# A change to a kernel

A Trainium2 kernel in raw Bass. Each change is traced through the code before it is run; then its result is given, and at the end why.

## The inputs

From the reference program:

~~~python
kernel_name = 'mk_decoder_preln_d1_seqx_r8_7b2801'
~~~

The reference program's inputs, by name, type and shape:

~~~text
x: float32 [128, 64, 128]
ctx_1024: float32 [128, 64, 128]
L0_attn_Wq: float32 [128, 128]
L0_attn_Wk: float32 [8, 128]
L0_attn_Wv: float32 [8, 128]
L0_xattn_Wi0: float32 [512, 256]
L0_xattn_Wh0: float32 [512, 128]
L0_xattn_bi0: float32 [512]
L0_xattn_bh0: float32 [512]
L0_xattn_Wi1: float32 [512, 128]
L0_xattn_Wh1: float32 [512, 128]
L0_xattn_bi1: float32 [512]
L0_xattn_bh1: float32 [512]
L0_xattn_Wq: float32 [128, 128]
L0_xattn_Wo: float32 [128, 256]
L0_xattn_bo: float32 [128]
L0_ffn_router_W: float32 [128, 8]
L0_ffn_router_b: float32 [8]
L0_ffn_W1: float32 [8, 128, 512]
L0_ffn_b1: float32 [8, 512]
L0_ffn_W2: float32 [8, 512, 128]
L0_ffn_b2: float32 [8, 128]
~~~

## The kernel

This version passes the check below. Parts that the changes do not touch are left out, as marked.

~~~python
from contextlib import ExitStack
import concourse.bass as bass
from concourse import mybir
F32 = mybir.dt.float32
F16 = mybir.dt.float16
BF16 = mybir.dt.bfloat16
I32 = mybir.dt.int32
U32 = mybir.dt.uint32
ALU = mybir.AluOpType
ACT = mybir.ActivationFunctionType
AX = mybir.AxisListType
P = 128
B, T, D = 128, 64, 128
NPAIR = B // 2
NH, DK = 16, 8
HG = 4
EPS = 1e-5
GB = B // 2
GP = GB // 2
NE, FF = 8, 512
FC = FF // P
WIDE = 512 // GP
PAD = (WIDE - 4) // 2
NSPLIT = 24
S = 4096.0
NT = B * T // P + NE
WX0, WA0, WH0, WI1, WH1 = 0, 4, 8, 12, 16
def wait(eng, semaphore, value):
    if not (isinstance(value, int) and value <= 0):
        eng.wait_ge(semaphore, value)
def decoder_kernel(nc, x, ctxT, wqT, wkT, wvT, wi0T, wh0T, bi0, bh0, wi1T, wh1T, bi1, bh1,
                   xwq, woT, bo, rw, rb, w1, b1, w2, b2, out):
    x1_dram = nc.dram_tensor("x1_scratch", [B, T, D], F32, kind="Internal").ap()
    xs_dram = nc.dram_tensor("sorted_x", [NT * P, D], F32, kind="Internal").ap()
    ys_dram = nc.dram_tensor("sorted_y", [NT * P, D], F32, kind="Internal").ap()
    with ExitStack() as persist:
        block_sems = []
        def sem(name):
            block_sems.append(nc.alloc_semaphore(name=name))
            return block_sems[-1]
        def clear_semaphores():
            nc.clear_and_free_semaphores(block_sems)
            nc.all_engine_barrier()
            block_sems.clear()
        def sbp(name, shape, dt=F32):
            return persist.enter_context(nc.sbuf_tensor(name, shape, dt))
# ... lines 47 to 49 left out
        X = sbp("X", [P, NPAIR * D])
        Xp = X[:, :].rearrange("p (n d) -> p n d", d=D)
        XA = X[:, :].rearrange("p (t b) -> p t b", b=B)
        s_const = sem("s_const")
        recurrence_ctx = ExitStack()
        def sbr(name, shape, dt=F32):
            return recurrence_ctx.enter_context(nc.sbuf_tensor(name, shape, dt))
        KH = sbr("KH", [P, 2, B * T], F16)
        VH = sbr("VH", [P, 2, NPAIR, D], F16)
        XT = sbr("XT", [P, 2, T, B], F16)
        WL = sbr("WL", [P, 20, 2, P], F16)
        WO2 = sbr("WO2", [P, 2, P], F16)
        BL = sbr("BL", [P, 2, 4 * P], BF16)
        onesb = sbr("onesb", [P, GB], BF16)
        II = sbr("II", [P, 64])
# ... lines 65 to 73 left out
        with ExitStack() as c1:
            def sb(name, shape, dt=F32):
                return c1.enter_context(nc.sbuf_tensor(name, shape, dt))
            def ps(name, shape, dt=F32):
                return c1.enter_context(nc.psum_tensor(name, shape, dt))
            CT = XT[:, :, :, :].rearrange("p a t b -> p (a t b)").bitcast(F32)
# ... lines 80 to 116 left out
            with nc.Block() as block:
                @block.sync
                def _(sync):
                    sync.dma_start(CT, ctxT).then_inc(s_ctx, 16)
                    sync.dma_start(xwq_sb[:, :], xwq).then_inc(s_wo, 16)
                    sync.dma_start(wo_sb[:, :, :], woT.rearrange("(a p) n -> p a n", a=2)).then_inc(s_wo, 16)
                    sync.dma_start(wq_sb[:, :], wqT).then_inc(s_wo, 16)
                    sync.dma_start(wk_sb[:, :], wkT).then_inc(s_wo, 16)
                    sync.dma_start(wv_sb[:, :], wvT).then_inc(s_wo, 16)
                    sync.dma_start(bo_sb[:, :], bo.rearrange("(p a) -> p a", a=1)).then_inc(s_wo, 16)
                    sync.dma_start(Xp, x.rearrange("(n two) t d -> (two t) n d", two=2)).then_inc(s_x, 16)
                    sync.wait_ge(s_x, 16)
                @block.scalar
                def _(act):
# ... lines 131 to 140 left out
                    for blk in range(20):
                        col = (S0 if blk < 12 else S1) + (8 if blk % 4 == 2 else 0)
                        nc.scalar.activation(WL[:, blk, 0, :], wl32[:, blk * P:(blk + 1) * P], ACT.Copy,
                                             scale=sc[:, col:col + 1]).then_inc(a_w, 1)
                    nc.scalar.activation(WO2[:, 0, :], wo_sb[:, 1, :], ACT.Copy,
                                         scale=sc[:, SV:SV + 1]).then_inc(a_w, 1)
                    for c in range(16):
                        act.wait_ge(p_k, c + 1)
                        nc.scalar.activation(KH[:, 0, c * 512:(c + 1) * 512], psA[:, c % 2, :], ACT.Copy,
                                             scale=sc[:, SK:SK + 1]).then_inc(a_k, 1)
                        act.wait_ge(p_v, c + 1)
                        nc.scalar.activation(VH[:, 0, 4 * c:4 * c + 4, :],
                                             psV[:, c % 2, :].rearrange("p (n d) -> p n d", d=D), ACT.Copy,
                                             scale=sc[:, SV:SV + 1]).then_inc(a_v, 1)
                @block.gpsimd
# ... lines 156 to 216 left out
                    def step(ins):
                        nonlocal n
                        n += 1
                        ins.then_inc(v_sc, 1)
                        dve.wait_ge(v_sc, n)
                    step(nc.vector.tensor_scalar(gm[:, :], psS[:, 128:136], 1e-12, 1e12, ALU.max, ALU.min))
                    step(nc.vector.tensor_scalar(pw[:, :].bitcast(I32), gm[:, :].bitcast(I32), 0x7F800000, None,
                                                 ALU.bitwise_and))
                    step(nc.vector.tensor_scalar(tmp[:, 0:2], pw[:, 0:2], 2.0 ** -13, None, ALU.mult))
                    step(nc.vector.scalar_tensor_tensor(tmp[:, 2:3], pw[:, 4:5], 2.0 ** -6, pw[:, 2:3],
                                                        ALU.mult, ALU.mult))
                    step(nc.vector.tensor_scalar(tmp[:, 4:5], pw[:, 4:5], 2.0 ** -8, 2.0 ** -6, ALU.max, ALU.mult))
                    step(nc.vector.tensor_tensor(tmp[:, 3:4], tmp[:, 4:5], pw[:, 3:4], ALU.mult))
                    step(nc.vector.reciprocal(sc[:, 0:4], tmp[:, 0:4]))
                    step(nc.vector.tensor_scalar(sc[:, 4:6], tmp[:, 0:2], 0.5 / S, None, ALU.mult))
                    step(nc.vector.tensor_scalar(sc[:, 6:8], tmp[:, 2:4], 1.0 / S, None, ALU.mult))
                    nc.vector.tensor_scalar(sc[:, 8:10], sc[:, 0:2], 2.0, None, ALU.mult).then_inc(v_scale, 1)
                    dve.wait_ge(s_const, 9)
                    nc.vector.tensor_reduce(pm[:, :], ident[:, :].rearrange("p (h k) -> p h k", h=2), AX.X,
                                            ALU.add).then_inc(v_pm, 1)
                    dve.wait_ge(v_pm, 1)
                    nc.vector.tensor_scalar(
                        smask[:, :].rearrange("p (n h k) -> p n h k", h=2, k=2),
                        pm[:, :].unsqueeze(1).unsqueeze(3).broadcast_to([P, GP, 2, 2]),
                        sc[:, IK:IK + 1], None, ALU.mult).then_inc(v_b, 1)
                    nc.vector.tensor_reduce(par[:, 0:1], ident[0:64, 0:64:2], AX.X, ALU.add).then_inc(v_b, 1)
                    nc.vector.tensor_reduce(par[:, 1:2], ident[0:64, 1:64:2], AX.X, ALU.add).then_inc(v_b, 1)
                    dve.wait_ge(v_b, 3)
                    nc.vector.tensor_scalar(pmask[:, :, :], par[:, :].unsqueeze(2).broadcast_to([64, 2, 64]),
                                            S, None, ALU.mult).then_inc(v_b, 1)
                    dve.wait_ge(s_b, 16 * 12)
                    dve.wait_ge(v_scale, 1)
                    n2 = 4
                    def step2(ins):
                        nonlocal n2
                        n2 += 1
                        ins.then_inc(v_b, 1)
                        dve.wait_ge(v_b, n2)
                    for layer in range(2):
                        step2(nc.vector.tensor_tensor(bw[:, :], bb[:, 2 * layer, :], bb[:, 2 * layer + 1, :], ALU.add))
                        step2(nc.vector.tensor_scalar(bw[:, :], bw[:, :], sc[:, layer:layer + 1], S, ALU.mult, ALU.mult))
                        step2(nc.vector.tensor_scalar(bw[:, 2 * P:3 * P], bw[:, 2 * P:3 * P], 2.0, None, ALU.mult))
                        for k in range(3):
                            step2(nc.vector.tensor_copy(bhi[:, :], bw[:, :]))
                            if k == 0:
                                step2(nc.vector.tensor_scalar(BL[:, layer, :], bhi[:, :], rowm[:, 0:1], None, ALU.mult))
                            else:
                                step2(nc.vector.scalar_tensor_tensor(BL[:, layer, :], bhi[:, :], rowm[:, k:k + 1],
                                                                     BL[:, layer, :], ALU.mult, ALU.add))
                            step2(nc.vector.tensor_tensor(bw[:, :], bw[:, :], bhi[:, :], ALU.subtract))
                    for blk in range(20):
                        col = (S0 if blk < 12 else S1) + (8 if blk % 4 == 2 else 0)
                        dve.wait_ge(a_w, blk + 1)
                        nc.vector.scalar_tensor_tensor(WL[:, blk, 1, :], wl32[:, blk * P:(blk + 1) * P],
                                                       sc[:, col:col + 1], WL[:, blk, 0, :],
                                                       ALU.mult, ALU.subtract).then_inc(v_w, 1)
                    dve.wait_ge(a_w, 21)
                    nc.vector.scalar_tensor_tensor(WO2[:, 1, :], wo_sb[:, 1, :], sc[:, SV:SV + 1], WO2[:, 0, :],
                                                   ALU.mult, ALU.subtract).then_inc(v_w, 1)
                    for c in range(16):
                        dve.wait_ge(a_k, c + 1)
                        nc.vector.scalar_tensor_tensor(KH[:, 1, c * 512:(c + 1) * 512], psA[:, c % 2, :],
                                                       sc[:, SK:SK + 1], KH[:, 0, c * 512:(c + 1) * 512],
                                                       ALU.mult, ALU.subtract).then_inc(v_k, 1)
                        dve.wait_ge(a_v, c + 1)
                        nc.vector.scalar_tensor_tensor(
                            VH[:, 1, 4 * c:4 * c + 4, :].rearrange("p n d -> p (n d)"), psV[:, c % 2, :],
                            sc[:, SV:SV + 1], VH[:, 0, 4 * c:4 * c + 4, :].rearrange("p n d -> p (n d)"),
                            ALU.mult, ALU.subtract).then_inc(v_v, 1)
        clear_semaphores()
        with ExitStack() as c2:
            def sb(name, shape, dt=F32):
                return c2.enter_context(nc.sbuf_tensor(name, shape, dt))
            def ps(name, shape, dt=F32):
                return c2.enter_context(nc.psum_tensor(name, shape, dt))
            QA = 4
            DOWN = 2.0 ** -18
            wrep = sb("wrep", [P, QA + 1, HG, 4, DK])
            wst = sb("wst", [P, 2, QA + 1, P], F16)
            wvs = sb("wvs", [P, 2, DK], F16)
            m4 = sb("m4", [P, 4])
            lo = sb("lo", [P, 2])
            s2 = sb("s2", [P, 8])
            pmv = sb("pmv", [P, 2])
            ob = sb("ob", [P, 2, 2, DK])
            st6 = sb("st6", [P, NPAIR, 6])
            mv = sb("mv", [P, NPAIR, 2])
            sd = sb("sd", [P, NPAIR])
            rs = sb("rs", [P, NPAIR])
            xn = sb("xn", [P, 2, D])
            xh = sb("xh", [P, 2, 2, P], F16)
            hq = sb("hq", [P, 512], F16)
            hk = sb("hk", [P, P], F16)
            QS = sb("QS", [P, 2, 512], F16)
            KS = sb("KS", [P, 2, P], F16)
            VB = sb("VB", [P, 2, 2, 2, DK])
            pmx = sb("pmx", [P, 2, NH])
            pr = sb("pr", [P, 2, NH, 64])
            prT = sb("prT", [P, 8, P])
            pv = sb("pv", [P, 512])
            rden = sb("rden", [P, NH])
            yv = sb("yv", [P, NH, DK])
            psSc = ps("psSc", [P, 4, 512])
            psQ = ps("psQ", [P, 512])
            psK = ps("psK", [P, 512])
            psT = ps("psT", [P, 2, 512])
            v_c = sem("v_c")
            v_s2 = sem("v_s2")
            a_w2 = sem("a_w2")
            v_w2 = sem("v_w2")
            v_st = sem("v_st")
            a_sd = sem("a_sd")
            v_rs = sem("v_rs")
            v_xn = sem("v_xn")
            p_xt = sem("p_xt")
            a_xh = sem("a_xh")
            v_xl = sem("v_xl")
            p_q = sem("p_q")
            a_hq = sem("a_hq")
            v_qs = sem("v_qs")
            v_vb = sem("v_vb")
            p_s = sem("p_s")
            v_m = sem("v_m")
            v_sub = sem("v_sub")
            a_ex = sem("a_ex")
            p_pt = sem("p_pt")
            a_pt = sem("a_pt")
            p_o = sem("p_o")
            a_o = sem("a_o")
            p_ot = sem("p_ot")
            v_rd = sem("v_rd")
            v_y = sem("v_y")
            v_x1 = sem("v_x1")
            def has(n):
                return not isinstance(n, int) or 0 <= n < NPAIR
            def run_steps(eng, step):
                for i in range(-3, 2):
                    step(i, i % 2)
                with eng.Fori(2, NPAIR - 5, 2) as i:
                    step(i, 0)
                    step(i + 1, 1)
                for i in range(NPAIR - 4, NPAIR + 1):
                    step(i, i % 2)
            with nc.Block() as block:
                @block.tensor
                def _(pe):
                    pe.wait_ge(v_c, 5)
                    pe.wait_ge(v_w2, QA + 2)
                    def split3(out, w, x, first=0):
                        for k, (a, b) in enumerate(((0, 0), (1, 0), (0, 1))):
                            mm = nc.tensor.matmul(out, w(a), x(b), start=(k == 0), stop=(k == 2))
                        return mm
                    def scores(n, u):
                        for a in range(QA):
                            for b in range(2):
                                for g in range(4):
                                    mm = nc.tensor.matmul(
                                        psSc[64 * b:64 * b + 64, g, 64 * a:64 * a + 64],
                                        QS[32 * g:32 * g + 32, u, a * P + 64 * b:a * P + 64 * b + 64],
                                        KS[32 * g:32 * g + 32, u, 64 * b:64 * b + 64],
                                        start=True, stop=True)
                        return mm
                    def step(i, u):
                        if has(i + 2):
                            n = i + 2
                            pe.wait_ge(v_xn, n + 1)
                            wait(pe, v_qs, n)
                            wait(pe, v_vb, n - 1)
                            nc.tensor.transpose(psK[:, 0:P], xn[:, u, :], ident[:, :]).then_inc(p_xt, 1)
                        if has(i + 1):
                            n = i + 1
                            pe.wait_ge(v_qs, n + 1)
                            wait(pe, v_sub, n)
                            scores(n, 1 - u).then_inc(p_s, 1)
                        if has(i - 1):
                            n = i - 1
                            pe.wait_ge(a_o, n + 1)
                            wait(pe, v_y, 2 * n)
                            for k in range(4):
                                c0 = 256 + k % 2 * P
                                mm = nc.tensor.transpose(psSc[:, k // 2, c0:c0 + P], pv[:, k * P:(k + 1) * P], ident[:, :])
                            mm.then_inc(p_ot, 1)
                        if has(i):
                            pe.wait_ge(a_ex, i + 1)
                            for hp in range(8):
                                mm = nc.tensor.transpose(psT[:, hp // 4, (hp % 4) * P:(hp % 4 + 1) * P],
                                                         pr[:, u, 2 * hp:2 * hp + 2, :].rearrange("p h k -> p (h k)"),
                                                         ident[:, :])
                                if hp % 4 == 3:
                                    mm.then_inc(p_pt, 1)
                        if has(i + 2):
                            n = i + 2
                            pe.wait_ge(a_xh, n + 1)
                            pe.wait_ge(v_xl, n + 1)
                            for a in range(QA):
                                split3(psQ[:, a * P:(a + 1) * P], lambda k: wst[:, k, a, :], lambda k: xh[:, u, k, :])
                            mm = split3(psK[:, P:2 * P], lambda k: wst[:, k, QA, :], lambda k: xh[:, u, k, :])
                        if has(i + 1):
                            wait(pe, v_vb, i + 1)
                            for b in range(2):
                                for h in range(2):
                                    mm = split3(psK[64 * h:64 * h + 64, 2 * P + DK * b:2 * P + DK * (b + 1)],
                                                lambda k: xh[:, 1 - u, k, 64 * b:64 * b + 64], lambda k: wvs[:, k, :])
                        if has(i + 2) or has(i + 1):
                            mm.then_inc(p_q, 1)
                        if has(i):
                            pe.wait_ge(v_vb, i + 1)
                            for half in range(2):
                                pe.wait_ge(a_pt, 2 * i + half + 1)
                                for w, c0 in ((VB[:, u, :, :, :], 0), (ob[:, :, :, :], 256)):
                                    for j in range(4):
                                        mm = nc.tensor.matmul(psT[32 * j:32 * j + 32, 0, c0 + half * P:c0 + (half + 1) * P],
                                                              w.rearrange("p a b d -> p (a b d)"), prT[:, 4 * half + j, :],
                                                              start=True, stop=True)
                            mm.then_inc(p_o, 1)
                    run_steps(pe, step)
                @block.scalar
                def _(act):
                    act.wait_ge(v_st, 2 * NPAIR + 1)
                    nc.scalar.activation(sd[:, :], sd[:, :], ACT.Sqrt).then_inc(a_sd, 1)
                    act.wait_ge(v_s2, 6)
                    act.wait_ge(v_c, 5)
                    for a in range(QA + 1):
                        nc.scalar.activation(wst[:, 0, a, :], wrep[:, a, :, :, :].rearrange("p g r d -> p (g r d)"), ACT.Copy,
                                             scale=s2[:, a // QA:a // QA + 1]).then_inc(a_w2, 1)
                    nc.scalar.activation(wvs[:, 0, :], wv_sb[:, :], ACT.Copy, scale=s2[:, 2:3]).then_inc(a_w2, 1)
                    def step(i, u):
                        if has(i - 1):
                            n = i - 1
                            act.wait_ge(p_o, n + 1)
                            wait(act, p_ot, n)
                            nc.scalar.activation(pv[:, :], psT[:, 0, :], ACT.Copy).then_inc(a_o, 1)
                        if has(i + 2):
                            n = i + 2
                            act.wait_ge(p_xt, n + 1)
                            nc.scalar.activation(xh[:, u, 0, :], psK[:, 0:P], ACT.Copy, scale=S).then_inc(a_xh, 1)
                        if has(i):
                            wait(act, p_o, i)
                            for k in range(2):
                                act.wait_ge(p_pt, 2 * i + k + 1)
                                nc.scalar.activation(prT[:, 4 * k:4 * k + 4, :].rearrange("p n t -> p (n t)"),
                                                     psT[:, k, :], ACT.Copy).then_inc(a_pt, 1)
                        if has(i + 2):
                            n = i + 2
                            act.wait_ge(p_q, n + 1)
                            wait(act, v_qs, n)
                            nc.scalar.activation(hq[:, :], psQ[:, :], ACT.Copy, scale=lo[:, 0:1]).then_inc(a_hq, 1)
                            nc.scalar.activation(hk[:, :], psK[:, P:2 * P], ACT.Copy, scale=lo[:, 1:2]).then_inc(a_hq, 1)
                        if has(i + 1):
                            act.wait_ge(v_sub, i + 2)
                            pn = pr[:, 1 - u, :, :].rearrange("p h k -> p (h k)")
                            nc.scalar.activation(pn, pn, ACT.Exp, scale=s2[:, 3:4]).then_inc(a_ex, 1)
                    run_steps(act, step)
                @block.vector
                def _(dve):
                    nc.vector.tensor_copy(
                        wrep[:, 0:QA, :, :, :].rearrange("p a g r d -> p (a g) r d"),
                        wq_sb[:, :].rearrange("p (h d) -> p h d", d=DK).unsqueeze(2).broadcast_to([P, NH, 4, DK])).then_inc(v_c, 1)
                    nc.vector.tensor_copy(
                        wrep[:, QA, :, :, :].rearrange("p g r d -> p (g r) d"),
                        wk_sb[:, :].unsqueeze(1).broadcast_to([P, 16, DK])).then_inc(v_c, 1)
                    nc.vector.tensor_reduce(m4[:, :], ident[:, :].rearrange("p (g r d) -> p r g d", g=4, r=4),
                                            AX.XY, ALU.add).then_inc(v_c, 1)
                    for b in range(2):
                        nc.vector.tensor_copy(ob[:, b, :, :], pm[:, :].unsqueeze(2).broadcast_to([P, 2, DK])).then_inc(v_c, 1)
                    dve.wait_ge(v_c, 5)
                    nc.vector.tensor_scalar(s2[:, 5:8], pw[:, 5:8], 2.0 ** -13, None, ALU.mult).then_inc(v_s2, 1)
                    dve.wait_ge(v_s2, 1)
                    nc.vector.reciprocal(s2[:, 0:3], s2[:, 5:8]).then_inc(v_s2, 1)
                    nc.vector.scalar_tensor_tensor(s2[:, 3:4], pw[:, 5:6], 2.0 ** -14 * DK ** -0.5, pw[:, 6:7],
                                                   ALU.mult, ALU.mult).then_inc(v_s2, 1)
                    nc.vector.tensor_scalar(s2[:, 4:5], pw[:, 7:8], 2.0 ** -13 / S, None, ALU.mult).then_inc(v_s2, 1)
                    dve.wait_ge(v_s2, 4)
                    nc.vector.tensor_scalar(pmv[:, :], pm[:, :], s2[:, 4:5], None, ALU.mult).then_inc(v_s2, 1)
                    nc.vector.tensor_tensor(lo[:, 0:1], m4[:, 2:3], m4[:, 3:4], ALU.add).then_inc(v_c, 1)
                    nc.vector.tensor_tensor(lo[:, 1:2], m4[:, 1:2], m4[:, 3:4], ALU.add).then_inc(v_c, 1)
                    dve.wait_ge(v_c, 7)
                    nc.vector.tensor_scalar(lo[:, :], lo[:, :], DOWN, None, ALU.mult).then_inc(v_s2, 1)
                    for n in range(NPAIR):
                        nc.vector.bn_stats(st6[:, n, :], Xp[:, n, :]).then_inc(v_st, 1)
                    for n in range(NPAIR):
                        dve.wait_ge(v_st, n + 1)
                        nc.vector.bn_aggr(mv[:, n, :], st6[:, n, :]).then_inc(v_st, 1)
                    dve.wait_ge(v_st, 2 * NPAIR)
                    nc.vector.tensor_scalar(sd[:, :], mv[:, :, 1], EPS, None, ALU.add).then_inc(v_st, 1)
                    for a in range(QA + 1):
                        dve.wait_ge(a_w2, a + 1)
                        nc.vector.scalar_tensor_tensor(wst[:, 1, a, :], wrep[:, a, :, :, :].rearrange("p g r d -> p (g r d)"),
                                                       s2[:, a // QA:a // QA + 1], wst[:, 0, a, :],
                                                       ALU.mult, ALU.subtract).then_inc(v_w2, 1)
                    dve.wait_ge(a_w2, QA + 2)
                    nc.vector.scalar_tensor_tensor(wvs[:, 1, :], wv_sb[:, :], s2[:, 2:3], wvs[:, 0, :],
                                                   ALU.mult, ALU.subtract).then_inc(v_w2, 1)
                    dve.wait_ge(a_sd, 1)
                    nc.vector.reciprocal(rs[:, :], sd[:, :]).then_inc(v_rs, 1)
                    dve.wait_ge(v_rs, 1)
                    dve.wait_ge(v_s2, 6)
                    mvf = mv[:, :, :].rearrange("p n k -> p (n k)")
                    def step(i, u):
                        if has(i + 2):
                            n = i + 2
                            dve.wait_ge(a_xh, n + 1)
                            nc.vector.scalar_tensor_tensor(xh[:, u, 1, :], psK[:, 0:P], S, xh[:, u, 0, :],
                                                           ALU.mult, ALU.subtract).then_inc(v_xl, 1)
                        if has(i + 3):
                            n = i + 3
                            wait(dve, p_xt, n - 1)
                            nc.vector.tensor_scalar(xn[:, 1 - u, :], X[:, bass.ds(n * D, D)], mvf[:, bass.ds(n * 2, 1)],
                                                    rs[:, bass.ds(n, 1)], ALU.subtract, ALU.mult).then_inc(v_xn, 1)
                        if has(i + 1):
                            n = i + 1
                            dve.wait_ge(p_s, n + 1)
                            if has(i - 1):
                                dve.wait_ge(p_ot, i)
                            sv = psSc[:, :, 0:256].rearrange("p g (a k) -> p g a k", a=QA)
                            mxv = pmx[:, 1 - u, :].rearrange("p (g a) -> p g a", g=4)
                            nc.vector.tensor_reduce(mxv, sv, AX.X, ALU.max).then_inc(v_m, 1)
                        if has(i - 1):
                            n = i - 1
                            dve.wait_ge(p_ot, n + 1)
                            for b in range(2):
                                q = slice(64 * b, 64 * b + 64)
                                nc.vector.reciprocal(
                                    rden[q, :].rearrange("p (k h) -> p k h", h=2),
                                    psSc[q, 1, 256:512].rearrange("p (k b h d) -> p k b h d", b=2, h=2, d=DK)[:, :, b, :, 0]
                                ).then_inc(v_rd, 1)
                            dve.wait_ge(v_rd, 2 * n + 2)
                            for b in range(2):
                                q = slice(64 * b, 64 * b + 64)
                                nc.vector.tensor_tensor(
                                    yv[q, :, :].rearrange("p (k h) d -> p k h d", h=2),
                                    psSc[q, 0, 256:512].rearrange("p (k b h d) -> p k b h d", b=2, h=2, d=DK)[:, :, b, :, :],
                                    rden[q, :].rearrange("p (k h) -> p k h", h=2).unsqueeze(3).broadcast_to([64, 8, 2, DK]),
                                    ALU.mult).then_inc(v_y, 1)
                        if has(i + 1):
                            n = i + 1
                            dve.wait_ge(v_m, n + 1)
                            wait(dve, p_pt, 2 * (n - 1))
                            nc.vector.tensor_tensor(pr[:, 1 - u, :, :].rearrange("p (g a) k -> p g a k", g=4), sv,
                                                    mxv.unsqueeze(3).broadcast_to([P, 4, QA, 64]),
                                                    ALU.subtract).then_inc(v_sub, 1)
                        if has(i - 1):
                            n = i - 1
                            dve.wait_ge(v_y, 2 * n + 2)
                            xrow = X[:, bass.ds(n * D, D)].rearrange("p (a g d) -> p a g d", a=QA, g=4)
                            nc.vector.tensor_tensor(xrow, xrow, yv[:, :, :].rearrange("p (g a) d -> p a g d", g=4),
                                                    ALU.add).then_inc(v_x1, 1)
                        if has(i + 2):
                            n = i + 2
                            dve.wait_ge(a_hq, 2 * n + 2)
                            nc.vector.scalar_tensor_tensor(KS[:, u, :], psK[:, P:2 * P], DOWN, hk[:, :],
                                                           ALU.mult, ALU.subtract)
                            nc.vector.scalar_tensor_tensor(QS[:, u, :], psQ[:, :], DOWN, hq[:, :],
                                                           ALU.mult, ALU.subtract).then_inc(v_qs, 1)
                        if has(i + 1):
                            n = i + 1
                            dve.wait_ge(p_q, n + 2)
                            wait(dve, p_o, n - 1)
                            nc.vector.tensor_tensor(
                                VB[:, 1 - u, :, :, :],
                                psK[:, 256:272].rearrange("p (b d) -> p b d", b=2).unsqueeze(2).broadcast_to([P, 2, 2, DK]),
                                pmv[:, :].unsqueeze(1).unsqueeze(3).broadcast_to([P, 2, 2, DK]),
                                ALU.mult).then_inc(v_vb, 1)
                    run_steps(dve, step)
        clear_semaphores()
        with ExitStack() as c3:
            def sb(name, shape, dt=F32):
                return c3.enter_context(nc.sbuf_tensor(name, shape, dt))
            st6 = sb("st6b", [P, NPAIR, 6])
            mv = sb("mvb", [P, NPAIR, 2])
            sd = sb("sdb", [P, NPAIR])
            rs = sb("rsb", [P, NPAIR])
            xn = sb("xnb", [P, 8, D])
            psX = c3.enter_context(nc.psum_tensor("psX", [P, 2, 512], F32))
            s_x1 = sem("s_x1")
            v_st = sem("v_st3")
            a_sd = sem("a_sd3")
            v_rs = sem("v_rs3")
            v_xn = sem("v_xn3")
            p_xt = sem("p_xt3")
            a_xt = sem("a_xt3")
            v_xt = sem("v_xt3")
            v_st3z = sem("v_st3z")
            NC4 = NPAIR // 4
            with nc.Block() as block:
                @block.sync
                def _(sync):
                    sync.dma_start(x1_dram.rearrange("(n two) t d -> (two t) n d", two=2), Xp).then_inc(s_x1, 16)
                    sync.wait_ge(s_x1, 16)
                @block.tensor
                def _(pe):
                    for c in range(NC4):
                        if c >= 2:
                            pe.wait_ge(v_xt, c - 1)
                        for n in range(4):
                            pe.wait_ge(v_xn, 4 * c + n + 1)
                            mm = nc.tensor.transpose(psX[:, c % 2, n * P:(n + 1) * P], xn[:, (4 * c + n) % 8, :], ident[:, :])
                        mm.then_inc(p_xt, 1)
                def parts(part, c):
                    return XT[:, part, :, 8 * c:8 * c + 8].rearrange("p t b -> p b t")
                @block.scalar
                def _(act):
                    act.wait_ge(v_st3z, 1)
                    nc.scalar.activation(sd[:, :], sd[:, :], ACT.Sqrt).then_inc(a_sd, 1)
                    for c in range(NC4):
                        act.wait_ge(p_xt, c + 1)
                        nc.scalar.activation(parts(0, c), psX[:, c % 2, :].rearrange("p (b t) -> p b t", t=T),
                                             ACT.Copy, scale=S).then_inc(a_xt, 1)
                @block.vector
                def _(dve):
                    for n in range(NPAIR):
                        nc.vector.bn_stats(st6[:, n, :], Xp[:, n, :]).then_inc(v_st, 1)
                    for n in range(NPAIR):
                        dve.wait_ge(v_st, n + 1)
                        nc.vector.bn_aggr(mv[:, n, :], st6[:, n, :]).then_inc(v_st, 1)
                    dve.wait_ge(v_st, 2 * NPAIR)
                    nc.vector.tensor_scalar(sd[:, :], mv[:, :, 1], EPS, None, ALU.add).then_inc(v_st3z, 1)
                    dve.wait_ge(a_sd, 1)
                    nc.vector.reciprocal(rs[:, :], sd[:, :]).then_inc(v_rs, 1)
                    dve.wait_ge(v_rs, 1)
                    for c in range(NC4 + 1):
                        if c < NC4:
                            if c >= 2:
                                dve.wait_ge(p_xt, c - 1)
# ... lines 641 to 650 left out
        with ExitStack() as c4:
            def sb(name, shape, dt=F32):
                return c4.enter_context(nc.sbuf_tensor(name, shape, dt))
            class Group:
                pass
            G = []
            for g in range(2):
# ... lines 658 to 678 left out
                ps = lambda n: c4.enter_context(nc.psum_tensor(f"{n}_{t}", [P, 512], F32))
# ... lines 680 to 714 left out
            def run_halves(half, eng):
                half(G[0], None, 0, None)
                half(G[1], G[0], 0, 0)
                half(G[0], G[1], 1, 0)
                with eng.Fori(1, T - 1) as t:
                    half(G[1], G[0], t, t)
                    half(G[0], G[1], t + 1, t)
                half(G[1], G[0], T - 1, T - 1)
                half(None, G[1], None, T - 1)
            with nc.Block() as block:
                @block.sync
                def _(sync):
                    sync.wait_ge(v_zt, 1)
                    for k in range(NT // 8):
                        sync.dma_start(xs_dram[k * 8 * P:(k + 1) * 8 * P, :].rearrange("(p j) d -> p (j d)", j=8),
                                       zt[:, :]).then_inc(d_z, 16)
                    sync.wait_ge(d_z, 16 * (NT // 8))
                @block.tensor
                def _(pe):
                    pe.wait_ge(s_zero, 18)
                    def gates(q, layer, blk, mov, parts=((0, 0), (1, 0), (0, 1))):
                        for j in range(4):
                            for w, m in parts:
                                mm = nc.tensor.matmul(q.z[layer][:, j * GB:(j + 1) * GB], WL[:, blk + j, w, :],
                                                      mov[m], start=False, stop=False, skip_group_check=True)
                        return mm
                    def gates_as_ready(q, layer, blk, mov, ready, t):
                        wait(pe, ready, 2 * t - 1)
                        gates(q, layer, blk, mov, ((0, 0), (1, 0)))
                        wait(pe, ready, 2 * t)
                        return gates(q, layer, blk, mov, ((0, 1),))
                    def bias(q, layer):
                        for j in range(4):
                            nc.tensor.matmul(q.z[layer][:, j * GB:(j + 1) * GB], BL[:, layer, j * P:(j + 1) * P],
                                             onesb[:, :], start=(j == 0), stop=False, skip_group_check=True)
                    def early0h(q):
                        bias(q, 0)
                        gates(q, 0, WH0, [q.h[0][:, 0:GB, k] for k in range(2)])
                    def early0x(q, t):
                        pe.wait_ge(q.s_xs, t + 1)
                        gates(q, 0, WX0, [q.xs[:, k, :] for k in range(2)]).then_inc(q.s_xu, 1)
                    def early1(q):
                        bias(q, 1)
                        gates(q, 1, WH1, [q.h[1][:, 0:GB, k] for k in range(2)])
                    def half(L, A, lt, at):
                        last = isinstance(at, int) and at == T - 1
                        def scores(n0, n1):
                            for n in range(n0, n1):
                                pair = A.g * GP + n
                                for k in range(2):
                                    mm = nc.tensor.matmul(A.S[:, WIDE * n:WIDE * (n + 1)],
                                                          KH[:, k, pair * P:(pair + 1) * P],
                                                          A.h[1][:, 2 * n:2 * n + WIDE // 2, :].rearrange("p b k -> p (b k)"),
                                                          start=(k == 0), stop=(k == 1))
                            return mm
# ... lines 770 to 774 left out
                        if A:
                            scores(NSPLIT, GP).then_inc(A.s_sc, 1)
                            if not last:
                                early0h(A)
                            pe.wait_ge(A.s_sm, at + 1)
# ... lines 780 to 782 left out
                            mm.then_inc(A.s_st, 1)
                            if not last:
                                early1(A)
                        if L:
                            gates_as_ready(L, 1, WI1, [L.h[0][:, 0:GB, k] for k in range(2)], L.s_h[0],
                                           lt + 1).then_inc(L.s_z[1], 1)
                        if A:
                            pe.wait_ge(A.s_pe, at + 1)
                            nc.tensor.transpose(A.S[:, 128:256], A.pe[:, :], ident[:, :]).then_inc(A.s_pt, 1)
                            if not last:
                                early0x(A, at + 1)
                        if A:
# ... lines 795 to 812 left out
                def _(act):
                    def half(L, A, lt, at):
                        def gate_tanh(l):
                            act.wait_ge(L.s_z[l], lt + 1)
                            nc.scalar.activation(L.gt[l][:, :, :].rearrange("p g b -> p (g b)"), L.z[l][:, 0:4 * GB],
                                                 ACT.Tanh, scale=sc[:, I0 + l:I0 + l + 1]).then_inc(L.s_tg[l], 1)
                        def out_gate(l):
                            act.wait_ge(L.s_tg[l], lt + 1)
                            nc.scalar.activation(L.os[l][:, :], L.gt[l][:, 3, :], ACT.Copy, scale=S / 2,
                                                 bias=S / 2).then_inc(L.s_os[l], 1)
                        def cell_tanh(l):
                            act.wait_ge(L.s_c[l], lt + 1)
                            nc.scalar.activation(L.tc[l][:, :], L.c[l][:, :], ACT.Tanh, scale=0.5).then_inc(L.s_tc[l], 1)
# ... lines 826 to 837 left out
                        if A:
                            act.wait_ge(A.s_ar, at + 1)
                            wait(act, A.s_ao, at)
                            nc.scalar.activation(A.a32[:, :], A.ar[:, :], ACT.Tanh, bias=bo_sb[:, 0:1],
                                                 scale=sc[:, IV:IV + 1]).then_inc(A.s_ta, 1)
                    run_halves(half, act)
                @block.gpsimd
                def _(pool):
# ... lines 846 to 857 left out
                    def half(L, A, lt, at):
                        if L:
                            if not (isinstance(lt, int) and lt == T - 1):
                                pool.wait_ge(L.s_xu, lt + 1)
                                pool.tensor_copy(L.xs[:, :, :], XTn(L, lt + 1)).then_inc(L.s_xs, 1)
                        if A:
                            pool.wait_ge(A.s_ta, at + 1)
                            pool.tensor_copy(X[:, bass.ds(at * B + A.g * GB, GB)], A.a32[:, :]).then_inc(A.s_ao, 1)
                    def XTn(L, t):
                        return XTf[:, :, bass.ds(t * B + L.g * GB, GB)]
# ... lines 868 to 882 left out
                        def cell(l):
                            dve.wait_ge(L.s_tg[l], lt + 1)
                            nc.vector.scalar_tensor_tensor(L.u[l][:, 0, :], L.gt[l][:, 1, :], 1.0, L.c[l][:, :],
                                                           ALU.add, ALU.mult).then_inc(L.s_uv[l], 1)
                            nc.vector.scalar_tensor_tensor(L.u[l][:, 1, :], L.gt[l][:, 0, :], 1.0, L.gt[l][:, 2, :],
                                                           ALU.add, ALU.mult).then_inc(L.s_uv[l], 1)
                            dve.wait_ge(L.s_uv[l], 2 * lt + 2)
                            nc.vector.scalar_tensor_tensor(L.c[l][:, :], L.u[l][:, 0, :], 0.5, L.u[l][:, 1, :],
                                                           ALU.mult, ALU.add).then_inc(L.s_c[l], 1)
                        def hidden(l):
                            dve.wait_ge(L.s_tc[l], lt + 1)
                            dve.wait_ge(L.s_os[l], lt + 1)
                            nc.vector.tensor_tensor(L.h[l][:, 0:GB, 0], L.os[l][:, :], L.tc[l][:, :],
                                                    ALU.mult).then_inc(L.s_h[l], 1)
                            nc.vector.tensor_tensor(L.h32[l][:, :], L.os[l][:, :], L.tc[l][:, :],
                                                    ALU.mult).then_inc(L.s_h32[l], 1)
                        def hidden_low(l):
                            dve.wait_ge(L.s_h32[l], lt + 1)
                            dve.wait_ge(L.s_h[l], 2 * lt + 1)
                            nc.vector.tensor_tensor(L.h[l][:, 0:GB, 1], L.h32[l][:, :], L.h[l][:, 0:GB, 0],
                                                    ALU.subtract).then_inc(L.s_h[l], 1)
# ... lines 904 to 949 left out
        with ExitStack() as c5:
            def sb(name, shape, dt=F32):
                return c5.enter_context(nc.sbuf_tensor(name, shape, dt))
            def ps(name, shape, dt=F32):
                return c5.enter_context(nc.psum_tensor(name, shape, dt))
            X2 = sb("X2", [P, T, D])
            XN = X[:, :].rearrange("p (t d) -> p t d", d=D)
# ... lines 957 to 1009 left out
            v_one = sem("v_one")
            v_sub = sem("v_sub5")
            a_eg = sem("a_eg")
            p_n = sem("p_n5")
# ... lines 1014 to 1030 left out
            NCH = T // 4
            x_rows = xs_dram.rearrange("(j p) d -> p j d", p=P)
            y_rows = ys_dram.rearrange("(j p) d -> p j d", p=P)
            with nc.Block() as block:
                @block.sync
                def _(sync):
# ... lines 1037 to 1044 left out
                    def load(j, u):
                        wait(sync, p_xt, j - 1)
                        sync.dma_start(xg[:, u, :], x_rows[:, bass.ds(j, 1), :].rearrange("p j d -> p (j d)")).then_inc(d_xg[u], 16)
                    def store(j, u):
                        sync.wait_ge(v_ys, j + 1)
                        sync.dma_start(y_rows[:, bass.ds(j, 1), :].rearrange("p j d -> p (j d)"), ys[:, u, :]).then_inc(d_ys[u], 16)
# ... lines 1051 to 1053 left out
                    def two(j):
                        load(j + 2, 0)
                        store(j, 0)
                        load(j + 3, 1)
                        store(j + 1, 1)
# ... lines 1059 to 1084 left out
                def _(pe):
# ... lines 1086 to 1092 left out
                    def logits(c):
                        pe.wait_ge(a_t, c + 1)
                        for n in range(4):
                            t = 4 * c + n
                            mm = nc.tensor.matmul(psL[:, t * NE:(t + 1) * NE], xT[:, c % 2, n * P:(n + 1) * P], rw_sb[:, :],
                                                  start=True, stop=True)
                        mm.then_inc(p_l, 1)
# ... lines 1100 to 1115 left out
                    def turn(j, u):
                        pe.wait_ge(d_xg[u], 8 * (j - u) + 16)
                        wait(pe, a_xt, j - 1)
                        nc.tensor.transpose(psX[:, u, 0:P], xg[:, u, :], ident[:, :]).then_inc(p_xt, 1)
                    def hidden(j, u):
                        col = pe.value_load(etab[0:1, 0, bass.ds(j, 1)], min_val=0, max_val=(NE - 1) * FF)
                        pe.wait_ge(a_xt, j + 1)
                        wait(pe, v_hb, j - 1)
                        nc.tensor.matmul(psH[:, u, :], xgT[:, u, :], w1_sb[:, bass.ds(col, FF)],
                                         start=True, stop=True).then_inc(p_h, 1)
                    def turn_hidden(j, u):
                        pe.wait_ge(v_hb, j + 1)
                        wait(pe, a_ht, j - 1)
                        for c in range(FC):
                            mm = nc.tensor.transpose(psHT[:, u, c * P:(c + 1) * P], hb[:, u, c * P:(c + 1) * P], ident[:, :])
                        mm.then_inc(p_ht, 1)
                    def output(j, u):
                        col = pe.value_load(etab[0:1, 0, bass.ds(j, 1)], min_val=0, max_val=(NE - 1) * FF)
                        pe.wait_ge(a_ht, j + 1)
                        wait(pe, v_ys, j - 1)
                        for c in range(FC):
                            mm = nc.tensor.matmul(psY[:, u, 0:P], hT[:, u, c, :], w2_sb[:, bass.ds(col + c * P, P)],
                                                  start=(c == 0), stop=(c == FC - 1))
                        mm.then_inc(p_y, 1)
# ... lines 1140 to 1142 left out
                    def step(j, u):
                        turn(j + 1, 1 - u)
                        turn_hidden(j, u)
                        hidden(j + 1, 1 - u)
                        output(j, u)
# ... lines 1148 to 1156 left out
                def _(act):
                    act.wait_ge(v_st, 2 * T + 1)
                    nc.scalar.activation(sd[:, :], sd[:, :], ACT.Sqrt).then_inc(a_sd, 1)
                    for c in range(NCH):
                        act.wait_ge(p_t, c + 1)
                        if c >= 2:
                            act.wait_ge(p_l, c - 1)
                        nc.scalar.activation(xT[:, c % 2, :], psX[:, c % 2, :], ACT.Copy).then_inc(a_t, 1)
                    act.wait_ge(v_sub, 2)
                    nc.scalar.activation(eg[:, :, :], eg[:, :, :], ACT.Exp).then_inc(a_eg, 1)
                    def turned(j, u):
                        act.wait_ge(p_xt, j + 1)
                        wait(act, p_h, j - 1)
                        nc.scalar.activation(xgT[:, u, :], psX[:, u, 0:P], ACT.Copy).then_inc(a_xt, 1)
                    def relu(j, u):
                        act.wait_ge(p_ht, j + 1)
                        wait(act, p_y, j - 1)
                        nc.scalar.activation(hT[:, u, :, :].rearrange("p c n -> p (c n)"), psHT[:, u, :],
                                             ACT.Relu).then_inc(a_ht, 1)
                    turned(0, 0)
                    def step(j, u):
                        turned(j + 1, 1 - u)
                        relu(j, u)
# ... lines 1180 to 1187 left out
                def _(dve):
# ... lines 1189 to 1214 left out
                    def step(ins):
                        nonlocal k
                        k += 1
                        ins.then_inc(v_r, 1)
                        dve.wait_ge(v_r, k)
# ... lines 1220 to 1225 left out
                    nc.vector.tensor_tensor(eg[:, :, :], lg[:, :, :], m1[:, :].unsqueeze(2).broadcast_to(full),
                                            ALU.subtract).then_inc(v_sub, 2)
                    step(nc.vector.tensor_tensor(one[:, :, :], lg[:, :, :], m1[:, :].unsqueeze(2).broadcast_to(full), ALU.is_equal))
                    step(nc.vector.tensor_tensor(one[:, :, :], one[:, :, :], wgt[:, :].unsqueeze(1).broadcast_to(full), ALU.mult))
# ... lines 1230 to 1260 left out
                    step(nc.vector.tensor_reduce(m1[:, :], eg[:, :, :], AX.X, ALU.add))
                    nc.vector.reciprocal(gate[:, :], m1[:, :]).then_inc(v_sub, 1)
                    dve.wait_ge(v_slot, 2)
                    def add_b1(j, u):
                        col = dve.value_load(etab[0:1, 0, bass.ds(j, 1)], min_val=0, max_val=(NE - 1) * FF)
                        dve.wait_ge(p_h, j + 1)
                        wait(dve, p_ht, j - 1)
                        nc.vector.tensor_tensor(hb[:, u, :], psH[:, u, :], b1_sb[:, bass.ds(col, FF)], ALU.add).then_inc(v_hb, 1)
                    def add_b2(j, u):
                        col = dve.value_load(etab[0:1, 1, bass.ds(j, 1)], min_val=0, max_val=(NE - 1) * D)
                        dve.wait_ge(p_y, j + 1)
                        wait(dve, d_ys[u], 8 * (j - u))
                        nc.vector.tensor_tensor(ys[:, u, :], psY[:, u, 0:P], b2_sb[:, bass.ds(col, D)], ALU.add).then_inc(v_ys, 1)
                    add_b1(0, 0)
                    def step2(j, u):
                        add_b1(j + 1, 1 - u)
                        add_b2(j, u)
# ... lines 1278 to 1284 left out
                    for t in range(T):
                        dve.wait_ge(d_yg[t // 4], 4 * 16)
                        if t == 0:
                            dve.wait_ge(v_sub, 3)
                        nc.vector.scalar_tensor_tensor(X2[:, t, :], XN[:, t, :], gate[:, t:t + 1], X2[:, t, :],
                                                       ALU.mult, ALU.add).then_inc(v_out, 1)
def kernel(**inputs):
# ... lines 1292 to 1312 left out
    for name, a in arrays.items():
        a = c(a)
        feed[f"in_{name}"] = a
        aps[name] = nc.dram_tensor(f"in_{name}", a.shape, mybir.dt.from_np(a.dtype), kind="ExternalInput").ap()
    o = nc.dram_tensor("out_0", [B, T, D], F32, kind="ExternalOutput").ap()
# ... lines 1318 to 1321 left out
~~~

## The check

Each version is built for the chip and then run in the instruction-level simulator with its race detector on. The run must end, and the outputs must be finite and agree with the reference within bounds. A version can fail by a data race, a semaphore race, a deadlock, NaN or inf, wrong values, a read of memory that it has not written, or a refusal by the build. The simulator fills memory that was never written with NaN and refuses most reads of bytes that still belong to an earlier tile.

## Change 1, to the kernel above

~~~diff
--- before.py
+++ after.py
@@ -441,11 +441,6 @@
                                              scale=s2[:, a // QA:a // QA + 1]).then_inc(a_w2, 1)
                     nc.scalar.activation(wvs[:, 0, :], wv_sb[:, :], ACT.Copy, scale=s2[:, 2:3]).then_inc(a_w2, 1)
                     def step(i, u):
-                        if has(i - 1):
-                            n = i - 1
-                            act.wait_ge(p_o, n + 1)
-                            wait(act, p_ot, n)
-                            nc.scalar.activation(pv[:, :], psT[:, 0, :], ACT.Copy).then_inc(a_o, 1)
                         if has(i + 2):
                             n = i + 2
                             act.wait_ge(p_xt, n + 1)
@@ -462,6 +457,10 @@
                             wait(act, v_qs, n)
                             nc.scalar.activation(hq[:, :], psQ[:, :], ACT.Copy, scale=lo[:, 0:1]).then_inc(a_hq, 1)
                             nc.scalar.activation(hk[:, :], psK[:, P:2 * P], ACT.Copy, scale=lo[:, 1:2]).then_inc(a_hq, 1)
+                        if has(i):
+                            act.wait_ge(p_o, i + 1)
+                            wait(act, p_ot, i)
+                            nc.scalar.activation(pv[:, :], psT[:, 0, :], ACT.Copy).then_inc(a_o, 1)
                         if has(i + 1):
                             act.wait_ge(v_sub, i + 2)
                             pn = pr[:, 1 - u, :, :].rearrange("p h k -> p (h k)")
~~~

### Trace

1. Hunk 1 removes from the ACT `step` the leading block for pair i-1: waits `p_o >= i` and `p_ot >= i-1`, the copy `psT[:, 0, :]` to `pv`, and the `a_o` increment. Hunk 2 adds the same copy for pair i, after the `hq`/`hk` copies and before Exp: waits `p_o >= i+1` and `p_ot >= i`. It touches PSUM psT bank 0, SBUF `pv`, and `a_o`. No new names or shapes appear.

2. Counts. `a_o` reaches i+1 in ACT step i rather than step i+1. The first copy falls in step 0 and the last in step 63, where PE step 63 brings `p_o` to 64. PE step 64 needs `a_o` 64, so all 64 increments remain. Steps -3 to -1 and 64 skip the block. In the Fori, i is always in range, as before.

3. Does the new wait deadlock? At i=10 ACT waits for `p_o` 11, the end of PE step 10. That step needs `a_o` 10 (ACT step 9), `a_ex` 11 (Exp in ACT step 9), `v_vb` 11 (DVE step 9) and `a_pt` 22 (earlier in ACT step 10). It also needs `v_sub` 11 from DVE step 9. None lies behind the new wait, so there is no cycle. The Exp after it needs `v_sub` 12 from DVE step 10, which waits for `p_s` 12, `p_ot` 10 and `p_pt` 20, all reachable.

4. Is `pv` overwritten too soon? PE step 10 transposes pair 9 from `pv` and raises `p_ot` to 10; the copy for pair 10 waits `p_ot >= 10`. Closed.

5. Is psT bank 0 safe? PE rewrites it in step 11 with the `pr` transposes, after `pe.wait_ge(a_o, n + 1)` with n=10, which is 11. The copy is finished by then.

6. The removed leading waits also stood before the `xh[:, u, 0, :]` write. The last PE reads of that slot are the V matmuls of PE step i-1, covered by `p_q` i+2, which ACT waited for in step i-1. The prT copies keep `wait(act, p_o, i)`. Nothing is lost here.

7. What did the old position of `a_o` order for PE? Formerly `a_o` i followed Exp for pair i in ACT's queue, and that Exp waits `v_sub` i+1. So PE's `pv` transposes in step i also came after DVE's subtract for pair i. Now `a_o` i is raised before that Exp. The PE transposes write `psSc[:, k // 2, c0:c0 + P]`, columns 256:512 of psSc banks 0 and 1. The subtract reads `sv`, columns 0:256 of all four banks: the same banks and the same partitions.

8. Middle trip, PE step 10: `scores(11)` first executes `wait(pe, v_sub, n)` with n=11. That covers the subtract for pair 10, independently of `a_o`. The order holds while `has(i + 1)` is true.

9. Last trips, PE step 63: has(65) and has(64) are false, so no `v_xn`, `v_qs` or `v_sub` wait is executed. The first waits are `a_o >= 63` and `v_y >= 124`, then the four transposes into psSc banks 0 and 1. `a_o` 63 comes from ACT step 62, whose copy needs `p_o` 63 and `p_ot` 62, before Exp for pair 63 waits `v_sub` 64. `v_y` 124 comes from DVE step 62, pair 61, and its `tensor_tensor` instructions stand before the subtract for pair 63 in that step.

10. Does another path order the subtract of pair 63 before PE step 63? PE step 62 waits `v_sub` 63, `a_ex` 63, `v_vb` 63 and `a_pt` 126; each follows DVE step 61 or earlier. The subtract's own waits are `v_m` 64 and `p_pt` 124, satisfied at PE step 61. `a_ex` 64, which implies `v_sub` 64, is waited for by PE only after the transposes. No path exists.

11. The column ranges differ, but the Trainium skill's PSUM page says that a TensorE write and a VectorE read of one bank and quadrant collide even at disjoint columns. The code's own `dve.wait_ge(p_ot, i)` before the max reduce guards exactly this pairing.

12. PE step 64 waits `v_y` 126 from DVE step 63, after the last subtract, so it is ordered. Weighing: counts, progress and data are sound; one unordered bank access remains, in PE step 63 against the subtract for pair 63. Timing might keep the two apart, since PE has transposes, matmuls and ACT copies first, but a detector that goes by ordering should report it. The forecast is a PSUM bank conflict.

Verdict before the run: it fails with a data race (chance of passing: 21 in 100).

### Result

The version failed with a data race.

~~~text
PsumBankConflict: PSUM bank conflict (core 0): PE WRITE(psSc) and the earlier DVE READ(psSc) both use PSUM bank 0, partitions 0-31, and nothing orders them: the earlier instruction is DVE instruction #1007 and engine PE is only synchronized with DVE instructions through #1006.
Prior Instruction I-2012 : DVE TensorTensor wait:S[p_pt]>=124 out=[dt.float32@pr_set+1024:[[2048, 128], [1, 1024]]] in=[dt.float32@psSc_set:[[2048, 128], [512, 4], [1, 256]], dt.float32@pmx_set+16:[[32, 128], [1, 16], [0, 64]]] op=AluOpType.subtract  update:S[v_sub]++1
Current Instruction I-1342 :  PE Matmult wait:S[v_y]>=124 out=[dt.float32@psSc_set+256:[[2048, 128], [1, 128]]] in=[dt.float32@ident_set:[[128, 128], [1, 128]], dt.float32@pv_set:[[512, 128], [1, 128]]] start_tensor_calc=True stop_tensor_calc=True is_transpose=True tile_size=(128, 128) tile_position=(0, 0) 
~~~

## Trying a fix

Steps 9 and 10 found this fault. PE I-1342, held by v_y>=124, writes psSc bank 0 while DVE I-2012 (#1007), updating v_sub, still reads it; synchronization reaches only #1006. PE needs v_sub 64 before the pair 62 transposes, without waiting for a nonexistent pair 64.

~~~diff
--- before.py
+++ after.py
@@ -393,4 +393,6 @@
                             pe.wait_ge(a_o, n + 1)
                             wait(pe, v_y, 2 * n)
+                            if has(i):
+                                pe.wait_ge(v_sub, i + 1)
                             for k in range(4):
                                 c0 = 256 + k % 2 * P
~~~

At PE step 63 the wait for v_sub 64 puts the transposes after the last subtract. That subtract needs p_s 64, p_ot 62 and p_pt 124, all raised by PE step 62, so no cycle forms. Earlier trips already wait for this count before scores, and step 64 skips it because has(64) is false. Another lost ordering could still be hidden, but the pv, psT and xh accesses remain ordered. Chance of passing: 94 in 100.

The patched version passed the check.

The run confirms that the wait for `v_sub` 64 orders the last subtract before PE step 63's transposes; the patched version was not run on a chip. The message reports a missing order between the two instructions; it does not show, as the try says, that the subtract was still reading when the transpose wrote. The patch cures the fault. In the earlier trips the same count was already waited for, so no order is added there. The move of the copy stays whole; only the overlap of those transposes with that subtract is given up. Moving `pe.wait_ge(a_ex, i + 1)` ahead of them, still under `has(i)`, would also give the order by the code, but it was not run.

## Why change 1 failed

The deciding rule, from the message and the Trainium skill's PSUM page, is that bank and quadrant count, not columns. Before the change, `a_o` 63 came in ACT step 63, behind step 62's Exp and its `act.wait_ge(v_sub, i + 2)`, so `pe.wait_ge(a_o, n + 1)` covered the subtract. By the skill, overlapping accesses on a chip raise `PSUM_COLLISION`, and the reader mostly gets wrong data; whether these two would overlap there was not tested.

The trace in hindsight. Steps 7 to 10 decided it: step 7 found what the old place of `a_o` implied, step 8 showed that `scores` replaces it at i = 10, and steps 9 and 10 found that step 63 has no replacement. In step 10, "satisfied at PE step 61" holds for `p_pt` 124 alone: `v_m` 64 comes from the max reduce for pair 63, which waits `p_s` 64 from PE step 62.

The result settles the doubt in step 12 whether timing might hide the pair: the detector reports it because nothing orders it. The pass of the patched version agrees with steps 3 to 6, which found no deadlock and no early overwrite. No deciding step rested on left-out lines.

To carry over. When a semaphore increment moves ahead of another instruction on its queue, list the waits that it used to follow, and check each consumer, in the drained last trips too, for an ordering that came only through them; for accesses of two different engines to PSUM compare banks and quadrants, not columns.
